# A change to a kernel

A Trainium2 kernel in Tile for eight cores. Each change is traced through the code before it is run; then its result is given, and at the end why.

## The inputs

From the reference program:

~~~python
kernel_name = 'mk_adaln_d2_jaxref_r4_6d753e'
~~~

The reference program's inputs, by name, type and shape, before any split over the cores:

~~~text
L0_attn_X: bfloat16 [2, 2048, 256]
L0_attn_W_q: bfloat16 [256, 256]
L0_attn_W_k: bfloat16 [256, 256]
L0_attn_W_v: bfloat16 [256, 256]
L0_attn_W_o: bfloat16 [256, 256]
L0_ffn_gate_w: bfloat16 [8, 256]
L0_ffn_expert_w: bfloat16 [8, 256, 256]
L0_c: bfloat16 [2, 256]
L0_wmod: bfloat16 [256, 1536]
L1_attn_key: bfloat16 [512, 4, 256]
L1_attn_value: bfloat16 [512, 4, 256]
L1_attn_u_w: bfloat16 [512, 256]
L1_attn_u_b: bfloat16 [512]
L1_attn_v_w: bfloat16 [512, 256]
L1_attn_v_b: bfloat16 [512]
L1_attn_o_w: bfloat16 [256, 512]
L1_attn_o_b: bfloat16 [256]
L1_attn_pos: bfloat16 [8, 511]
L1_attn_zero: bfloat16 [8, 1]
L1_attn_neg: bfloat16 [8, 511]
L1_ffn_ln_w: bfloat16 [256]
L1_ffn_Wg: bfloat16 [256, 8]
L1_ffn_bg: bfloat16 [8]
L1_ffn_W1a: bfloat16 [8, 256, 1024]
L1_ffn_b1a: bfloat16 [8, 1024]
L1_ffn_W1b: bfloat16 [8, 256, 1024]
L1_ffn_b1b: bfloat16 [8, 1024]
L1_ffn_W2: bfloat16 [8, 1024, 256]
L1_ffn_b2: bfloat16 [8, 256]
L1_c: bfloat16 [2, 256]
L1_wmod: bfloat16 [256, 1536]
~~~

## The kernel

This version passes the check below.

~~~python
import contextlib
import numpy as np
import ml_dtypes
import concourse.bass as bass
import concourse.tile as tile
from concourse import mybir
from concourse.kernels.custom_comms.mesh import tile_mesh_allgather_device, tile_mesh_alltoall_device
F32 = mybir.dt.float32
BF = mybir.dt.bfloat16
AF = mybir.ActivationFunctionType
OP = mybir.AluOpType
AX = mybir.AxisListType
RG = [list(range(8))]
NPBF = ml_dtypes.bfloat16
def input_shard_spec():
    hg = ("core_b", "hbm")
    return {
        "L0_attn_W_q": (hg, None),
        "L0_attn_W_k": (hg, None),
        "L0_attn_W_v": (hg, None),
    }
def _consts():
    perm = np.zeros((64, 3 * 128 + 64), np.float32)
    for h in range(4):
        for d in range(16):
            src = 16 * h + d
            rot_src = 16 * h + (d ^ 1)
            sgn = -1.0 if d % 2 == 0 else 1.0
            perm[src, 32 * h + d] = 1.0
            perm[rot_src, 32 * h + 16 + d] = sgn
            for r in range(2):
                perm[src, 128 + 32 * h + 16 * r + d] = 1.0
                perm[rot_src, 256 + 32 * h + 16 * r + d] = sgn
    perm[:, 384:] = np.eye(64)
    theta = 10000.0 ** (-2.0 * np.arange(8, dtype=np.float32) / 16)
    ang = np.arange(2048, dtype=np.float32)[None, :] * theta[:, None].astype(np.float32)
    cos, sin = np.cos(ang), np.sin(ang)
    tq = np.zeros((128, 2048), np.float32)
    tck = np.zeros((128, 2048), np.float32)
    tsk = np.zeros((128, 2048), np.float32)
    for h in range(4):
        for d in range(16):
            tq[32 * h + d] = cos[d // 2]
            tq[32 * h + 16 + d] = sin[d // 2]
            for r in range(2):
                tck[32 * h + 16 * r + d] = cos[d // 2]
                tsk[32 * h + 16 * r + d] = sin[d // 2]
    rope = np.stack([tq, tck, tsk], 1)
    ident = np.eye(128, dtype=np.float32)
    tri = (np.arange(128)[None, :] >= np.arange(128)[:, None]).astype(np.float32)
    tri4 = np.concatenate([tri, tri], 1)
    ones = np.ones((128, 128), np.float32)
    zz = np.zeros((128, 128), np.float32)
    c128 = np.concatenate([ident, tri4, ones, zz, ident, zz], 1)
    sel = np.zeros((8, 8 * 128 + 512), np.float32)
    for e in range(8):
        sel[e, e * 128 : (e + 1) * 128] = 1.0
        sel[e, 1024 + e * 64 : 1024 + (e + 1) * 64] = 1.0
    neg = -1e30 * (np.arange(128)[None, :] > np.arange(128)[:, None]).astype(np.float32)
    hsel = np.repeat(np.eye(4, dtype=np.float32), 32, 0)
    gd = np.concatenate([neg, neg.T, hsel], 1)
    rev = np.tile(8.0 - np.arange(8, dtype=np.float32), (128, 4))
    return perm, rope, c128, sel, rev, gd
def kernel(tc, ins, outs):
    nc = tc.nc
    V, S, G, T = nc.vector, nc.scalar, nc.gpsimd, nc.tensor
    out = outs[0]
    perm_np, rope_np, c128_np, sel_np, rev_np, gd_np = _consts()
    perm_d = nc.inline_tensor(perm_np.astype(NPBF), name="perm_c")
    rope_d = nc.inline_tensor(rope_np.astype(NPBF), name="rope_c")
    c128_d = nc.inline_tensor(c128_np.astype(NPBF), name="c128_c")
    sel_d = nc.inline_tensor(sel_np.astype(NPBF), name="sel_c")
    gd_d = nc.inline_tensor(gd_np.astype(NPBF), name="gd_c")
    rev_d = nc.inline_tensor(rev_np[:, :16].copy(), name="rev_c")
    pid_d = nc.inline_tensor((np.arange(8) // 4).astype(np.float32).reshape(8, 1), name="pid_c")
    pid = nc.sync.partition_id()
    with contextlib.ExitStack() as es:
        cp = es.enter_context(tc.sbuf_pool(name="cp", bufs=1))
        ps = es.enter_context(tc.psum_pool(name="ps", bufs=4))
        po = es.enter_context(tc.psum_pool(name="po", bufs=3))
        wk = es.enter_context(tc.sbuf_pool(name="wkb", bufs=1))
        ea = contextlib.ExitStack()
        ap = ea.enter_context(tc.sbuf_pool(name="ap", bufs=1))
        wa_ = ea.enter_context(tc.sbuf_pool(name="wka", bufs=2))
        def big(shape, dt=F32):
            return ps.tile(shape, dt, tag="S", name="psS")
        def gen(shape, dt=F32):
            return po.tile(shape, dt, tag="g", name="psG")
        def ld(eng, shape, src, name, dt=BF, pool=None):
            t = (pool or cp).tile(shape, dt, name=name)
            eng.dma_start(t[:], src)
            return t
        def bc(ap2, shape):
            return ap2.rearrange("p (a o) -> p a o", o=1).broadcast_to(shape)
        X = ins["L0_attn_X"]
        xb = X[bass.ds(pid // 4, 1)].rearrange("b (t p) d -> p (b t) d", p=128)
        def slot(tag, n=6144):
            return cp.tile([128, n], BF, tag=tag, name=tag)
        bh = slot("slot_bh", 8192)
        batch_x = bh[:, 0:4096].rearrange("p (a b) -> p a b", a=16)
        hT = bh[:, 4096:8192].rearrange("p (a b) -> p a b", a=2)
        rope = slot("slot_rope")[:, :].rearrange("p (a b) -> p a b", a=3)
        wmall = slot("slot_wm")
        wts = slot("slot_wts")
        wmv = [ins[f"L{l}_wmod"].rearrange("(k p) f -> p k f", p=128) for l in range(2)]
        cT = [ap.tile([128, 2, 2], BF, name=f"cT{l}") for l in range(2)]
        wm = [wmall[:, 3072 * l : 3072 * l + 3072].rearrange("p (a b) -> p a b", a=2) for l in range(2)]
        nc.sync.dma_start(batch_x[:, 0:4, :], xb[:, 0:4, :])
        for l in range(2):
            for b in range(2):
                nc.scalar.dma_start(cT[l][:, :, b : b + 1], ins[f"L{l}_c"][b].rearrange("(k p o) -> p k o", p=128, o=1))
        nc.gpsimd.dma_start(wm[0][:, :, 0:512], wmv[0][:, :, 0:512])
        c128 = ld(nc.sync, [128, 896], c128_d[:, :], "c128")
        wq = ld(nc.gpsimd, [64, 256], ins["L0_attn_W_q"][:, :], "wq", pool=ap)
        wkk = ld(nc.gpsimd, [64, 256], ins["L0_attn_W_k"][:, :], "wkk", pool=ap)
        wv = ld(nc.gpsimd, [64, 256], ins["L0_attn_W_v"][:, :], "wv", pool=ap)
        perm = ld(nc.sync, [64, 448], perm_d[:, :], "perm", pool=ap)
        gd = ld(nc.gpsimd, [128, 260], gd_d[:, :], "gd", pool=ap)
        pidp = ap.tile([128, 1], F32, name="pidp")
        nc.sync.dma_start(pidp[:], pid_d[bass.ds(pid, 1), :].to_broadcast([128, 1]))
        nc.sync.dma_start(rope[:, :, 0:512], rope_d[:, :, 0:512])
        for q in range(1, 4):
            nc.sync.dma_start(batch_x[:, 4 * q : 4 * q + 4, :], xb[:, 4 * q : 4 * q + 4, :])
            nc.sync.dma_start(rope[:, :, q * 512 : (q + 1) * 512], rope_d[:, :, q * 512 : (q + 1) * 512])
        nc.sync.dma_start(wm[0][:, :, 512:1536], wmv[0][:, :, 512:1536])
        nc.sync.dma_start(wm[1], wmv[1])
        xo = cp.tile([128, 2, 2, 256], BF, name="xo")
        xr = X.rearrange("b (j r p) d -> r p j b d", j=2, r=8)
        for j in range(2):
            nc.sync.dma_start(xo[:, j], xr[bass.ds(pid, 1)][0, :, j])
        sel = ld(nc.sync, [8, 1536], sel_d[:, :], "sel")
        wo = ld(nc.sync, [128, 2, 256], ins["L0_attn_W_o"].rearrange("(k p) d -> p k d", p=128), "wo", pool=ap)
        gw = ld(nc.sync, [8, 256], ins["L0_ffn_gate_w"][:, :], "gw", pool=ap)
        ew = wts[:, 0:4096].rearrange("p (e k h) -> p e k h", e=8, k=2)
        nc.sync.dma_start(ew, ins["L0_ffn_expert_w"].rearrange("e (k p) h -> p e k h", p=128))
        rev = ld(nc.sync, [128, 2, 8], rev_d[:, :].rearrange("p (a b) -> p a b", a=2), "rev", F32)
        uw = wts[:, 4096:5120].rearrange("p (k h) -> p k h", k=4)
        nc.sync.dma_start(uw, ins["L1_attn_u_w"].rearrange("(k p) h -> p k h", p=128))
        vw = wts[:, 5120:6144].rearrange("p (k h) -> p k h", k=4)
        nc.sync.dma_start(vw, ins["L1_attn_v_w"].rearrange("(k p) h -> p k h", p=128))
        ow = ld(nc.sync, [128, 2, 512], ins["L1_attn_o_w"].rearrange("(k p) h -> p k h", p=128), "ow", pool=ap)
        rows = ap.tile([16, 128], BF, name="rows")
        nc.sync.dma_start(rows[0:4], ins["L1_attn_u_b"].rearrange("(m p) -> m p", p=128))
        nc.sync.dma_start(rows[4:8], ins["L1_attn_v_b"].rearrange("(m p) -> m p", p=128))
        nc.sync.dma_start(rows[8:10], ins["L1_ffn_ln_w"].rearrange("(m p) -> m p", p=128))
        zpn = ap.tile([8, 3], BF, name="zpn")
        nc.sync.dma_start(zpn[:, 0:1], ins["L1_attn_zero"][:, :])
        nc.sync.dma_start(zpn[:, 1:2], ins["L1_attn_pos"][:, 0:1])
        nc.sync.dma_start(zpn[:, 2:3], ins["L1_attn_neg"][:, 0:1])
        ob = ld(nc.sync, [1, 256], ins["L1_attn_o_b"].rearrange("(o f) -> o f", o=1), "ob")
        bg = ld(nc.sync, [1, 8], ins["L1_ffn_bg"].rearrange("(o f) -> o f", o=1), "bg")
        wg = ld(nc.sync, [128, 2, 8], ins["L1_ffn_Wg"].rearrange("(k p) e -> p k e", p=128), "wg")
        b1 = ap.tile([128, 128], BF, name="b1")
        nc.sync.dma_start(b1[0:64], ins["L1_ffn_b1a"].rearrange("e (m p) -> (e m) p", p=128))
        nc.sync.dma_start(b1[64:128], ins["L1_ffn_b1b"].rearrange("e (m p) -> (e m) p", p=128))
        b2 = ld(nc.sync, [8, 256], ins["L1_ffn_b2"][:, :], "b2")
        w1a, w1b, w2 = [], [], []
        def load_expert(e, t):
            w1a.append(t[:, 0:2048].rearrange("p (k f) -> p k f", k=2))
            w1b.append(t[:, 2048:4096].rearrange("p (k f) -> p k f", k=2))
            w2.append(t[:, 4096:6144].rearrange("p (k f) -> p k f", k=8))
            nc.sync.dma_start(w1a[e], ins["L1_ffn_W1a"][e].rearrange("(k p) f -> p k f", p=128))
            nc.sync.dma_start(w1b[e], ins["L1_ffn_W1b"][e].rearrange("(k p) f -> p k f", p=128))
            nc.sync.dma_start(w2[e], ins["L1_ffn_W2"][e].rearrange("(k p) f -> p k f", p=128))
        ident = c128[:, 0:128]
        tri2 = c128[:, 128:384].rearrange("p (a b) -> p a b", a=2)
        ones = c128[:, 384:512]
        def idpad(k):
            return c128[:, 640 - 128 * k : 896 - 128 * k]
        half = cp.tile([128, 4], F32, name="half")
        V.memset(half[:], 0.5)
        econ = cp.tile([128, 2], F32, name="econ")
        V.memset(econ[:], float(np.e))
        mhalf = cp.tile([128, 4], F32, name="mhalf")
        V.memset(mhalf[:], -0.5)
        order = es.enter_context(contextlib.ExitStack())
        order.enter_context(tc.manual_schedule(engines={mybir.EngineType.DVE}))
        def ln_apply(dst, src, n, wkp, nm):
            for _ in ln_steps(dst, src, n, wkp, nm):
                pass
        def ln_steps(dst, src, n, wkp, nm):
            st = wkp.tile([128, n, 6], F32, name=f"st{nm}")
            mv = wkp.tile([128, n, 2], F32, name=f"mv{nm}")
            rs = wkp.tile([128, n], F32, name=f"rs{nm}")
            for i in range(n):
                V.bn_stats(st[:, i, :], src[:, i, :])
                V.bn_aggr(mv[:, i, :], st[:, i, :])
            V.tensor_scalar(rs[:], mv[:, :, 1], 1e-5, None, OP.add)
            G.tensor_tensor(rs[:], rs[:], mhalf[:, 0:n], OP.pow)
            yield 0
            for i in range(n):
                V.tensor_scalar(dst[:, i, :], src[:, i, :], mv[:, i, 0:1], rs[:, i : i + 1], OP.subtract, OP.mult)
        xns, lns = {}, {}
        def ln_stats(q):
            xns[q] = wa_.tile([128, 4, 256], BF, name="xn", bufs=2)
            lns[q] = ln_steps(xns[q], batch_x[:, 4 * q : 4 * q + 4, :], 4, wa_, "a")
            next(lns[q])
        def ln_finish(q):
            for _ in lns[q]:
                pass
        ln_stats(0)
        sil = []
        for l in range(2):
            th = ap.tile([128, 2, 2], F32, name=f"th{l}")
            S.activation(th[:], cT[l][:], AF.Tanh, scale=0.5)
            sf = ap.tile([128, 2, 2], F32, name=f"sf{l}")
            cf = ap.tile([128, 2, 2], F32, name=f"cf{l}")
            V.tensor_scalar(cf[:], cT[l][:], 0.5, None, OP.mult)
            V.scalar_tensor_tensor(sf[:], th[:], 1.0, cf[:], OP.add, OP.mult)
            sh = ap.tile([128, 2, 2], BF, name=f"sh{l}")
            V.tensor_copy(sh[:], sf[:])
            sl = ap.tile([128, 2, 2], BF, name=f"sl{l}")
            V.tensor_sub(sl[:], sf[:], sh[:])
            sil.append((sh, sl))
        modT = [cp.tile([128, 12, 2], F32, name=f"modT{l}") for l in range(2)]
        def mods(l, c0, c1):
            pm = gen([128, 12, 2])
            for ch in range(c0, c1):
                n = 0
                for k in range(2):
                    for part in sil[l]:
                        T.matmul(pm[:, ch, :], lhsT=wm[l][:, k, ch * 128 : (ch + 1) * 128], rhs=part[:, k, :],
                                 start=(n == 0), stop=(n == 3))
                        n += 1
            V.tensor_copy(modT[l][:, c0:c1, :], pm[:, c0:c1, :])
            for ch in (2, 8):
                if c0 <= ch < c1:
                    V.tensor_scalar(modT[l][:, ch : ch + 2, :], modT[l][:, ch : ch + 2, :], 1.0, None, OP.add)
            for ch in (4, 10):
                if c0 <= ch < c1:
                    g = modT[l][:, ch : ch + 2, :]
                    sgn = ap.tile([128, 2, 2], F32, name=f"sgn{l}{ch}")
                    mag = ap.tile([128, 2, 2], F32, name=f"mag{l}{ch}")
                    V.tensor_scalar(sgn[:], g, 0.0, 2.0, OP.is_ge, OP.mult)
                    V.tensor_scalar(mag[:], g, -1.0, 0.25, OP.mult, OP.max)
                    V.tensor_tensor(mag[:], mag[:], g, OP.max)
                    V.scalar_tensor_tensor(g, sgn[:], 1.0, mag[:], OP.subtract, OP.mult)
        mods(0, 0, 4)
        dm = ap.tile([128, 4], F32, name="dm")
        ma = ap.tile([128, 4], F32, name="ma")
        V.tensor_sub(dm[:], modT[0][:, 0:4, 1], modT[0][:, 0:4, 0])
        V.scalar_tensor_tensor(ma[:], dm[:], pidp[:, 0:1], modT[0][:, 0:4, 0], OP.mult, OP.add)
        wqT = ap.tile([128, 2, 448], BF, name="wqT")
        for k in range(2):
            pw = gen([128, 448])
            T.matmul(pw[:, 0:128], lhsT=wq[:, k * 128 : (k + 1) * 128], rhs=perm[:, 0:128], start=True, stop=True)
            T.matmul(pw[:, 128:384], lhsT=wkk[:, k * 128 : (k + 1) * 128], rhs=perm[:, 128:384], start=True, stop=True)
            T.matmul(pw[:, 384:448], lhsT=wv[:, k * 128 : (k + 1) * 128], rhs=perm[:, 384:448], start=True, stop=True)
            S.copy(wqT[:, k, :], pw[:])
        ln_finish(0)
        ln_stats(1)
        qT = ap.tile([128, 2048], BF, name="qT")
        kTm = ap.tile([128, 4, 2048], BF, name="kTm")
        fb = ap.tile([128, 8, 64], BF, name="fb")
        nm = ap.tile([128, 2, 16, 4], F32, name="nm")
        for lo in (512, 1024, 1536):
            G.memset(kTm[:, :, lo : lo + 512], 0.0)
        va = ap.tile([128, 16, 4, 17], BF, name="va")
        G.memset(va[:, :, :, 16:17], 1.0)
        for lo, hi in ((0, 512),):
            for h in range(4):
                S.copy(kTm[:, h, lo:hi].rearrange("p (a b) -> p a b", b=128), c128[:, 512:640].rearrange("p (o f) -> p o f", o=1).broadcast_to([128, (hi - lo) // 128, 128]))
        snd = [cp.tile([128, 8, 64], BF, name=f"snd{j}") for j in range(2)]
        rcv = [cp.tile([128, 8, 64], BF, name=f"rcv{j}") for j in range(2)]
        pnorm = {}
        def stage_a(q):
            sl = slice(q * 512, (q + 1) * 512)
            xn = xns[q]
            pts = []
            for k in range(2):
                pt = gen([128, 512], BF)
                for i in range(4):
                    T.transpose(pt[:, i * 128 : (i + 1) * 128], xn[:, i, k * 128 : (k + 1) * 128], ident)
                pts.append(pt)
            for k in range(2):
                if q == 0:
                    S.activation(hT[:, k, sl], pts[k][:], AF.Identity, bias=ma[:, k : k + 1], scale=ma[:, 2 + k : 3 + k])
                else:
                    V.tensor_scalar(hT[:, k, sl], pts[k][:], ma[:, 2 + k : 3 + k], ma[:, k : k + 1], OP.mult, OP.add)
            yield 1.8
            k1 = wa_.tile([128, 512], F32, name="k1", bufs=1)
            k2 = wa_.tile([128, 512], F32, name="k2", bufs=1)
            for r, dst in ((1, k1), (2, k2), (0, None)):
                pq = gen([128, 512])
                for k in range(2):
                    T.matmul(pq[:], lhsT=wqT[:, k, 128 * r : 128 * r + 128], rhs=hT[:, k, sl], start=(k == 0), stop=(k == 1))
                V.tensor_mul(dst[:] if dst is not None else qT[:, sl], pq[:], rope[:, r, sl])
                if r == 2:
                    kc = wa_.tile([128, 512], BF, name="kc", bufs=2)
                    V.tensor_add(kc[:], k1[:], k2[:])
                yield 0.6
            pv = gen([128, 4, 64])
            for i in range(4):
                t = 4 * q + i
                for k in range(2):
                    T.matmul(pv[:, i, :], lhsT=hT[:, k, t * 128 : (t + 1) * 128], rhs=wqT[:, k, 384:448], start=(k == 0), stop=(k == 1))
            if q == 0:
                S.copy(va[:, 4 * q : 4 * q + 4, :, 0:16], pv[:].rearrange("p i (h d) -> p i h d", h=4))
            else:
                V.tensor_copy(va[:, 4 * q : 4 * q + 4, :, 0:16], pv[:].rearrange("p i (h d) -> p i h d", h=4))
            for h in range(4):
                V.tensor_copy(kTm[32 * h : 32 * h + 32, h, sl], kc[32 * h : 32 * h + 32, :])
            ready_a.add(q)
            if q < 3:
                ln_finish(q + 1)
            if q < 2:
                ln_stats(q + 2)
            if q == 1:
                G.memset(fb[:], 0.0)
            sqs = []
            for src in (qT[:, sl], kc[:]):
                sq = wa_.tile([128, 512], BF, name="sq", bufs=2)
                V.tensor_mul(sq[:], src, src)
                sqs.append(sq)
            yield 2.6
            pn = gen([128, 2, 4, 4])
            for i in range(2):
                for t in range(4):
                    T.matmul(pn[:, i, t, :], lhsT=sqs[i][:, t * 128 : (t + 1) * 128], rhs=gd[:, 256:260], start=True, stop=True)
            V.tensor_copy(nm[:, :, 4 * q : 4 * q + 4, :], pn[:])
            yield 0.8
        def guard():
            nx = ap.tile([128, 2, 4], BF, name="nx")
            V.tensor_reduce(nx[:], nm[:].rearrange("p i t h -> p i h t"), AX.X, OP.max)
            yield 0.6
            pn = gen([4, 2, 128], BF)
            for i in range(2):
                T.transpose(pn[:, i, :], nx[:, i, :], ident)
            n2 = ap.tile([4, 2], F32, name="n2")
            V.tensor_reduce(n2[:], pn[:], AX.X, OP.max)
            npd = ap.tile([4, 1], BF, name="npd")
            V.tensor_tensor(npd[:], n2[:, 0:1], n2[:, 1:2], OP.mult)
            yield 1.2
            pn = gen([128, 1])
            T.matmul(pn[:], lhsT=ones[0:4, :], rhs=npd[:], start=True, stop=True)
            okf = ap.tile([128, 1], F32, name="okf")
            V.tensor_scalar(okf[:], pn[:], 2.0 * 16.0 * 3600.0, None, OP.is_le)
            flg = ap.tile([128, 1], mybir.dt.int32, name="flg")
            V.tensor_scalar(flg[:], okf[:], -1.0, 1.0, OP.mult, OP.add)
            flags.append(flg)
            yield 0.6
        def true_max(qc):
            mn = wa_.tile([128, 4, 4], BF, name="mn", bufs=1)
            mc = wa_.tile([128, 5], F32, name="mc")
            pt = gen([4, 512], BF)
            for i in range(4):
                qt = 4 * qc + i
                for h in range(4):
                    nch = qt // 4 + 1
                    for c in range(nch):
                        nk = min(512, (qt + 1) * 128 - 512 * c)
                        sp = gen([128, 512])
                        full = nk - 128 if c == nch - 1 else nk
                        qs = qT[:, qt * 128 : (qt + 1) * 128]
                        if full:
                            T.matmul(sp[:, 0:full], lhsT=qs, rhs=kTm[:, h, 512 * c : 512 * c + full], start=True, stop=True)
                        if full < nk:
                            T.matmul(sp[:, full:nk], lhsT=qs, rhs=kTm[:, h, qt * 128 : (qt + 1) * 128], start=True, stop=False)
                            T.matmul(sp[:, full:nk], lhsT=ident, rhs=gd[:, 0:128], start=False, stop=True)
                        V.tensor_reduce(mc[:, c : c + 1], sp[:, 0:nk], AX.X, OP.max)
                    V.tensor_reduce(mc[:, 4:5], mc[:, 0:nch], AX.X, OP.max)
                    V.tensor_scalar(mn[:, i, h : h + 1], mc[:, 4:5], -1.0, None, OP.mult)
                T.transpose(pt[:, i * 128 : (i + 1) * 128], mn[:, i, :], ident)
            mT = wa_.tile([4, 512], BF, name="mTq", bufs=1)
            V.tensor_copy(mT[:], pt[:])
            return mT
        LAG = 3
        def attn(chunks, mTs=None, dsts=None, done=None):
            pend = []
            o = {}
            def pv(item):
                qc, kt, h, q0, pT, first, last = item
                if first:
                    o[qc] = gen([128, 4, 4, 17]) if mTs else po.tile([128, 4, 4, 17], F32, tag="o", name="psO", bufs=1)
                for qt in range(q0, 4 * qc + 4):
                    T.matmul(o[qc][:, qt - 4 * qc, h, :], lhsT=pT[:, (qt - q0) * 128 : (qt - q0 + 1) * 128], rhs=va[:, kt, h, :],
                             start=(first and qt == q0), stop=(kt == qt), skip_group_check=True)
                if last:
                    rc = wa_.tile([128, 4, 4], F32, name="rc")
                    V.reciprocal(rc[:], o[qc][:, :, :, 16])
                    dst = dsts[qc // 2]
                    for i in range(4):
                        V.tensor_tensor(dst[:, (qc % 2) * 4 + i, :].rearrange("p (h d) -> p h d", h=4), o[qc][:, i, :, 0:16],
                                        bc(rc[:, i, :], [128, 4, 16]), OP.mult)
                    if done:
                        done(qc)
            for qc in chunks:
                mT = mTs(qc) if mTs else None
                n = 4 * qc + 4
                for kt in range(n):
                    q0 = max(kt, 4 * qc)
                    w = (4 * qc + 4 - q0) * 128
                    for h in range(4):
                        sp = gen([128, 512]) if mTs else big([128, 512])
                        diag = kt >= 4 * qc
                        if diag:
                            T.matmul(sp[:, 0:128], lhsT=ident, rhs=gd[:, 128:256], start=True, stop=False, skip_group_check=True)
                        T.matmul(sp[:, 0:w], lhsT=kTm[:, h, kt * 128 : (kt + 1) * 128], rhs=qT[:, q0 * 128 : q0 * 128 + w],
                                 start=not diag, stop=(mT is None), skip_group_check=True)
                        if mT is not None:
                            T.matmul(sp[:, 0:w], lhsT=sel[0:4, h * 128 : (h + 1) * 128], rhs=mT[:, 512 - w : 512], start=False, stop=True,
                                     skip_group_check=True)
                        pT = wa_.tile([128, 512], BF, tag="pTf" if mTs else "pT", name="pT", bufs=2 if mTs else 6)
                        S.activation(pT[:, 0:w], sp[:, 0:w], AF.Exp, scale=0.25)
                        pend.append((qc, kt, h, q0, pT, kt == 0 and h == 0, kt == n - 1 and h == 3))
                        if len(pend) > LAG:
                            pv(pend.pop(0))
                        yield None
            while pend:
                pv(pend.pop(0))
        def exchange(j):
            tile_mesh_alltoall_device(tc, rcv[j][:], snd[j][:], replica_groups=RG)
        def tr_group(blocks, dst):
            n = len(blocks)
            c = dst.shape[-1]
            for i in range(0, n, 8):
                g = min(8, n - i)
                pt = gen([128, 8, c], BF)
                for q in range(g):
                    blk = blocks[i + q]
                    r = blk.shape[0]
                    T.transpose(pt[:, q, :], blk, ident[0:r, 0:r])
                V.tensor_copy(dst[:, i : i + g, :], pt[:, 0:g, :])
                yield 1.2
        woT = cp.tile([128, 4, 128], BF, name="woT")
        ewT = cp.tile([128, 32, 128], BF, name="ewT")
        uwT = cp.tile([128, 8, 128], BF, name="uwT")
        vwT = cp.tile([128, 8, 128], BF, name="vwT")
        owT = cp.tile([128, 8, 128], BF, name="owT")
        gwT = cp.tile([128, 2, 8], BF, name="gwT")
        rT = cp.tile([128, 10], F32, name="rT")
        rTh = cp.tile([128, 10], F32, name="rTh")
        b1T = cp.tile([128, 2, 8, 8], F32, name="b1T")
        mixd = cp.tile([128, 4, 3, 128], BF, name="mixd")
        mbc = [cp.tile([128, 6, 2, 256], BF, name=f"mbc{l}") for l in range(2)]
        def prep_bcast(l, c):
            dgs = []
            for b in range(2):
                for k in range(2):
                    dg = wa_.tile([128, 128], BF, name="dg", bufs=8)
                    V.tensor_scalar(dg[:], ident, modT[l][:, 2 * c + k, b : b + 1], None, OP.mult)
                    dgs.append(dg)
            yield 1.8
            pg = gen([128, 2, 256])
            for b in range(2):
                for k in range(2):
                    T.matmul(pg[:, b, k * 128 : (k + 1) * 128], lhsT=ones, rhs=dgs[2 * b + k][:], start=True, stop=True)
            V.tensor_copy(mbc[l][:, c], pg[:])
        def prep0():
            yield from tr_group([wo[:, ke, kd * 128 : (kd + 1) * 128] for kd in range(2) for ke in range(2)], woT[:])
            marks.add("p_wo")
            yield from tr_group([gw[:, k * 128 : (k + 1) * 128] for k in range(2)], gwT[:])
            mods(0, 4, 12)
            yield 1.5
            for c in (2, 3, 4):
                yield from prep_bcast(0, c)
            marks.add("p_bc0")
            yield from prep_bcast(0, 5)
            marks.add("p_bc0b")
            yield from tr_group([ew[:, e, kf, kh * 128 : (kh + 1) * 128] for e in range(8) for kh in range(2) for kf in range(2)], ewT[:])
            marks.add("p_ew")
        def prep1():
            mods(1, 0, 12)
            yield 1.5
            for c in (0, 1):
                yield from prep_bcast(1, c)
            marks.add("p_bc1")
            yield from tr_group([vw[:, m, kh * 128 : (kh + 1) * 128] for kh in range(2) for m in range(4)], vwT[:])
            yield from tr_group([uw[:, m, kh * 128 : (kh + 1) * 128] for kh in range(2) for m in range(4)], uwT[:])
            pt = gen([128, 10], BF)
            T.transpose(pt[:], rows[0:10, :], ident[0:10, 0:10])
            V.tensor_copy(rT[:], pt[:])
            V.tensor_scalar(rTh[:], rT[:], 0.5, None, OP.mult)
            marks.add("p_uv")
            yield from prep_bcast(1, 2)
            marks.add("p_bc1b")
            pc = gen([128, 4, 3])
            for m in range(4):
                T.matmul(pc[:, m, :], lhsT=sel[:, 1024 + m * 128 : 1024 + (m + 1) * 128], rhs=zpn[:], start=True, stop=True)
            coef = ap.tile([128, 4, 3], F32, name="coef")
            V.tensor_copy(coef[:], pc[:])
            for m in range(4):
                for j in range(3):
                    V.tensor_scalar(mixd[:, m, j, :], ident, coef[:, m, j : j + 1], None, OP.mult)
            yield 1.0
            marks.add("p_mix")
            yield from tr_group([ow[:, me, kf * 128 : (kf + 1) * 128] for kf in range(4) for me in range(2)], owT[:])
            marks.add("p_ow")
            for c in (3, 4, 5):
                yield from prep_bcast(1, c)
            pt = gen([128, 128], BF)
            T.transpose(pt[:], b1[:], ident)
            V.tensor_copy(b1T[:].rearrange("p a b c -> p (a b c)"), pt[:])
        marks = set()
        sides = []
        clock = [0.0]
        def step_side(sd):
            g = sd[1]
            try:
                r = next(g)
            except StopIteration:
                sides.remove(sd)
                return
            if isinstance(r, str):
                sd[2] = r
            else:
                sd[0] = clock[0] + r
        def run_ready():
            for sd in list(sides):
                n = 0
                while sd in sides and sd[0] <= clock[0] and n < 20:
                    if sd[2] is not None:
                        if sd[2] not in marks:
                            break
                        sd[2] = None
                    step_side(sd)
                    n += 1
        def advance():
            live = [sd for sd in sides if sd[2] is None or sd[2] in marks]
            assert live, [sd[2] for sd in sides]
            clock[0] = max(clock[0], min(sd[0] for sd in live))
            run_ready()
        def add_side(g, delay=0.0):
            sides.append([clock[0] + delay, g, None])
        def flush(key=None):
            while sides and (key is None or key not in marks):
                advance()
        def load_some(items):
            for e, tag, n in items:
                load_expert(e, slot(tag, n))
        ready_a = set()
        flags = []
        def ln_mod(src, l, cs, nm):
            h = wk.tile([128, 2, 256], BF, name=f"h{nm}")
            yield from ln_steps(h, src, 2, wk, "b")
            V.tensor_mul(h[:], h[:], mbc[l][:, cs + 1])
            V.tensor_add(h[:], h[:], mbc[l][:, cs])
            return h
        def evac(j, d, p):
            if j == 0:
                V.tensor_copy(d, p)
            else:
                S.copy(d, p)
        def transp_pe(h):
            pt = gen([128, 2, 256], BF)
            for k in range(2):
                for b in range(2):
                    T.transpose(pt[:, k, b * 128 : (b + 1) * 128], h[:, b, k * 128 : (k + 1) * 128], ident)
            return pt
        def meansq(h):
            ss = wk.tile([128, 2], F32, name="ss")
            junk = wk.tile([128, 256], BF, name="junk")
            for b in range(2):
                V.scalar_tensor_tensor(junk[:], h[:, b, :], 1.0 / 256, h[:, b, :], OP.mult, OP.mult, accum_out=ss[:, b : b + 1])
            return ss
        def first_max(lg, nm):
            mx = wk.tile([128, 2], F32, name=f"mx{nm}")
            V.tensor_reduce(mx[:], lg[:], AX.X, OP.max)
            msk = wk.tile([128, 2, 8], F32, name=f"msk{nm}")
            V.tensor_tensor(msk[:], lg[:], bc(mx[:], [128, 2, 8]), OP.is_ge)
            V.tensor_mul(msk[:], msk[:], rev[:])
            m2 = wk.tile([128, 2], F32, name=f"m2{nm}")
            V.tensor_reduce(m2[:], msk[:], AX.X, OP.max)
            oh = wk.tile([128, 2, 8], F32, name=f"oh{nm}")
            V.tensor_tensor(oh[:], rev[:], bc(m2[:], [128, 2, 8]), OP.is_equal)
            return mx, oh
        dres = {}
        def chain(j):
            pt = gen([128, 2, 256], BF)
            for k in range(2):
                for b in range(2):
                    T.transpose(pt[:, k, b * 128 : (b + 1) * 128], rcv[j][:, 4 * b + 2 * k : 4 * b + 2 * k + 2, :], ident)
            aT = wk.tile([128, 2, 256], BF, name="aT")
            evac(j, aT[:], pt[:])
            yield 1.0
            if j == 0:
                yield "p_wo"
            pj = gen([128, 2, 256])
            for b in range(2):
                for k in range(2):
                    T.matmul(pj[:, b, :], lhsT=aT[:, k, b * 128 : (b + 1) * 128], rhs=woT[:, 2 * k : 2 * k + 2, :], start=(k == 0), stop=(k == 1))
            if j == 0:
                yield "p_bc0"
            x1 = wk.tile([128, 2, 256], F32, name="x1")
            V.tensor_mul(x1[:], pj[:], mbc[0][:, 2])
            V.tensor_add(x1[:], x1[:], xo[:, j])
            h2 = yield from ln_mod(x1, 0, 3, "2")
            yield 5.5
            pt = transp_pe(h2)
            h2T = wk.tile([128, 2, 256], BF, name="h2T")
            evac(j, h2T[:], pt[:])
            yield 1.0
            pl = gen([128, 2, 8])
            for b in range(2):
                for k in range(2):
                    T.matmul(pl[:, b, :], lhsT=h2T[:, k, b * 128 : (b + 1) * 128], rhs=gwT[:, k, :], start=(k == 0), stop=(k == 1))
            lg = wk.tile([128, 2, 8], F32, name="lg0")
            V.tensor_copy(lg[:], pl[:])
            _, oh = first_max(lg, "a")
            ohb = wk.tile([128, 2, 8], BF, name="ohb")
            V.tensor_copy(ohb[:], oh[:])
            yield 2.0
            pm_ = gen([8, 256], BF)
            for b in range(2):
                T.transpose(pm_[:, b * 128 : (b + 1) * 128], ohb[:, b, :], ident)
            mT = wk.tile([8, 256], BF, name="mT")
            V.tensor_copy(mT[:], pm_[:])
            yield 0.8
            if j == 0:
                yield "p_ew"
            pf = gen([128, 2, 256])
            pbs = {}
            def pb_(e):
                pbs[e] = gen([128, 256])
                T.matmul(pbs[e][:], lhsT=sel[:, e * 128 : (e + 1) * 128], rhs=mT[:], start=True, stop=True)
            hes = {}
            pb_(0)
            for b in range(2):
                for k in range(2):
                    T.matmul(pf[:, b, :], lhsT=h2T[:, k, b * 128 : (b + 1) * 128], rhs=idpad(k), start=(b == 0 and k == 0), stop=False, skip_group_check=True)
            yield 0.3
            for e in range(9):
                if e < 8:
                    hes[e] = wk.tile([128, 2, 256], BF, name="he", bufs=3)
                    V.tensor_tensor(hes[e][:], h2T[:], pbs[e][:].rearrange("p (o f) -> p o f", o=1).broadcast_to([128, 2, 256]), OP.mult)
                if e < 7:
                    pb_(e + 1)
                if e > 0:
                    for b in range(2):
                        for k in range(2):
                            T.matmul(pf[:, b, :], lhsT=hes[e - 1][:, k, b * 128 : (b + 1) * 128], rhs=ewT[:, 4 * (e - 1) + 2 * k : 4 * (e - 1) + 2 * k + 2, :],
                                     start=False, stop=(e == 8 and k == 1), skip_group_check=True)
                yield 0.75
            x2 = wk.tile([128, 2, 256], F32, name="x2")
            if j == 0:
                yield "p_bc0b"
            V.tensor_mul(x2[:], pf[:], mbc[0][:, 5])
            V.tensor_add(x2[:], x2[:], x1[:])
            if j == 0:
                yield "p_bc1"
            h3 = yield from ln_mod(x2, 1, 0, "3")
            ms = meansq(h3)
            r = wk.tile([128, 2], F32, name="r3")
            G.tensor_tensor(r[:], ms[:], half[:, 0:2], OP.pow)
            yield 0
            V.tensor_scalar(r[:], r[:], 1e-8, None, OP.add)
            V.reciprocal(r[:], r[:])
            xq = wk.tile([128, 2, 256], BF, name="xq")
            for b in range(2):
                V.tensor_scalar(xq[:, b, :], h3[:, b, :], r[:, b : b + 1], None, OP.mult)
            base = wk.tile([128, 2, 256], F32, name="base")
            if j == 0:
                yield 3.0
                yield "p_bc1b"
            nc.gpsimd.tensor_mul(base[:], h3[:], mbc[1][:, 2])
            nc.gpsimd.tensor_add(base[:], base[:], x2[:])
            yield 5.0 if j == 0 else 8.0
            pt = transp_pe(xq)
            xqT = wk.tile([128, 2, 256], BF, name="xqT")
            evac(j, xqT[:], pt[:])
            yield 1.0
            if j == 0:
                yield "p_uv"
            uT = wk.tile([128, 4, 256], BF, name="uT", bufs=1)
            vT = wk.tile([128, 4, 256], BF, name="vT", bufs=1)
            for (dst, wT, boff) in ((vT, vwT, 4), (uT, uwT, 0)):
                for mp in range(2):
                    pu = gen([128, 2, 256])
                    th = wk.tile([128, 2, 256], BF, name="th")
                    av = wk.tile([128, 2, 256], BF, name="av")
                    for mm in range(2):
                        m = 2 * mp + mm
                        for k in range(2):
                            T.matmul(pu[:, mm, :], lhsT=wT[:, 4 * k + m, :], rhs=xqT[:, k, :], start=(k == 0), stop=(k == 1))
                    for mm in range(2):
                        m = 2 * mp + mm
                        if j == 0:
                            S.activation(th[:, mm, :], pu[:, mm, :], AF.Tanh, bias=rTh[:, boff + m : boff + m + 1], scale=0.5)
                            V.tensor_scalar(av[:, mm, :], pu[:, mm, :], rT[:, boff + m : boff + m + 1], None, OP.add)
                        else:
                            S.activation(dst[:, m, :], pu[:, mm, :], AF.Silu, bias=rT[:, boff + m : boff + m + 1])
                    if j == 0:
                        V.scalar_tensor_tensor(dst[:, 2 * mp : 2 * mp + 2, :], th[:], 1.0, av[:], OP.add, OP.mult)
                    yield 1.0
            uy = wk.tile([128, 4, 256], BF, name="uy", bufs=1)
            if j == 0:
                yield "p_mix"
            for mp in range(2):
                py = gen([128, 2, 256])
                for mm in range(2):
                    m = 2 * mp + mm
                    v0, v1 = vT[:, m, 0:128], vT[:, m, 128:256]
                    T.matmul(py[:, mm, 0:128], lhsT=mixd[:, m, 0, :], rhs=v0, start=True, stop=False)
                    T.matmul(py[:, mm, 0:128], lhsT=mixd[:, m, 2, :], rhs=v1, start=False, stop=True)
                    T.matmul(py[:, mm, 128:256], lhsT=mixd[:, m, 0, :], rhs=v1, start=True, stop=False)
                    T.matmul(py[:, mm, 128:256], lhsT=mixd[:, m, 1, :], rhs=v0, start=False, stop=True)
                V.scalar_tensor_tensor(uy[:, 2 * mp : 2 * mp + 2, :], py[:], 0.25 if j == 0 else 1.0, uT[:, 2 * mp : 2 * mp + 2, :], OP.mult, OP.mult)
                yield 0.6
            yield 0.6
            if j == 0:
                yield "p_ow"
            pz = gen([128, 2, 256])
            for b in range(2):
                for m in range(4):
                    T.matmul(pz[:, b, :], lhsT=uy[:, m, b * 128 : (b + 1) * 128], rhs=owT[:, 2 * m : 2 * m + 2, :], start=(m == 0), stop=False)
                T.matmul(pz[:, b, :], lhsT=ones[0:1, :], rhs=ob[:], start=False, stop=True)
            x3 = wk.tile([128, 2, 256], F32, name="x3", bufs=2)
            V.tensor_mul(x3[:], pz[:], mbc[1][:, 2])
            V.tensor_add(x3[:], x3[:], base[:])
            if j == 0:
                yield "prep"
            h4 = yield from ln_mod(x3, 1, 3, "4")
            ms = meansq(h4)
            r4 = wk.tile([128, 2], F32, name="r4")
            V.tensor_scalar(r4[:], ms[:], float(np.finfo(np.float32).eps), None, OP.add)
            G.tensor_tensor(r4[:], r4[:], mhalf[:, 0:2], OP.pow)
            yield 0
            xn = wk.tile([128, 2, 256], BF, name="xnm")
            for b in range(2):
                V.tensor_scalar(xn[:, b, :], h4[:, b, :], r4[:, b : b + 1], None, OP.mult)
            yield 8.5
            pt = transp_pe(xn)
            xmT = wk.tile([128, 2, 256], BF, name="xmT", bufs=2)
            for k in range(2):
                if j == 0:
                    V.tensor_scalar(xmT[:, k], pt[:, k], rT[:, 8 + k : 9 + k], None, OP.mult)
                else:
                    S.mul(xmT[:, k], pt[:, k], rT[:, 8 + k : 9 + k])
            dres[j] = [x3, xmT, None, None]
            marks.add(f"xm{j}")
            yield 1.2
            pl = gen([128, 2, 8])
            for b in range(2):
                for k in range(2):
                    T.matmul(pl[:, b, :], lhsT=xmT[:, k, b * 128 : (b + 1) * 128], rhs=wg[:, k, :], start=(k == 0), stop=False)
                T.matmul(pl[:, b, :], lhsT=ones[0:1, :], rhs=bg[:], start=False, stop=True)
            lg = wk.tile([128, 2, 8], F32, name="lg")
            V.tensor_copy(lg[:], pl[:])
            m1, oh1 = first_max(lg, "b")
            lgm = wk.tile([128, 2, 8], F32, name="lgm")
            V.scalar_tensor_tensor(lgm[:], oh1[:], -1e30, lg[:], OP.mult, OP.add)
            m2, oh2 = first_max(lgm, "c")
            df = wk.tile([128, 2], F32, name="df")
            V.tensor_sub(df[:], m2[:], m1[:])
            wa = wk.tile([128, 2], F32, name="wa")
            G.tensor_tensor(wa[:], econ[:], df[:], OP.pow)
            yield 0
            V.tensor_scalar(wa[:], wa[:], 1.0, None, OP.add)
            V.reciprocal(wa[:], wa[:])
            wb = wk.tile([128, 2], F32, name="wb")
            V.tensor_scalar(wb[:], wa[:], -1.0, 1.0, OP.mult, OP.add)
            we = wk.tile([128, 2, 8], F32, name="we", bufs=2)
            V.tensor_tensor(oh1[:], oh1[:], bc(wa[:], [128, 2, 8]), OP.mult)
            V.tensor_tensor(oh2[:], oh2[:], bc(wb[:], [128, 2, 8]), OP.mult)
            V.tensor_add(we[:], oh1[:], oh2[:])
            web = wk.tile([128, 2, 8], BF, name="web")
            V.tensor_copy(web[:], we[:])
            yield 5.5
            pm_ = gen([8, 256], BF)
            for b in range(2):
                T.transpose(pm_[:, b * 128 : (b + 1) * 128], web[:, b, :], ident)
            weT = wk.tile([8, 256], BF, name="weT")
            V.tensor_copy(weT[:], pm_[:])
            yield 0.8
            pa = gen([128, 2, 256])
            for b in range(2):
                T.matmul(pa[:, b, :], lhsT=weT[:, b * 128 : (b + 1) * 128], rhs=b2[:], start=True, stop=True)
            acc = wk.tile([128, 2, 256], F32, name="acc", bufs=2)
            evac(j, acc[:], pa[:])
            dres[j][2] = we
            dres[j][3] = acc
            marks.add(f"acc{j}")
        def moe(j):
            x3, xmT, _, _ = dres[j]
            hhs, pys = {}, {}
            def second(e, n):
                if n == 0:
                    pys[e] = po.tile([128, 2, 256], F32, tag="o", name="psY", bufs=1)
                b, f0 = n // 4, 2 * (n % 4)
                for f in (f0, f0 + 1):
                    T.matmul(pys[e][:, b, :], lhsT=hhs[e][:, f, b * 128 : (b + 1) * 128], rhs=w2[e][:, f, :], start=(f == 0), stop=(f == 7))
                if n == 7:
                    we, acc = dres[j][2], dres[j][3]
                    for b in range(2):
                        V.scalar_tensor_tensor(acc[:, b, :], pys[e][:, b, :], we[:, b, e : e + 1], acc[:, b, :], OP.mult, OP.add)
            todo = []
            for e in range(8):
                hhs[e] = bp.tile([128, 8, 256], BF, name="hh", bufs=3)
                for f in range(8):
                    fs = slice(f * 128, (f + 1) * 128)
                    pab = big([128, 2, 256])
                    for wi, w in enumerate((w1a[e], w1b[e])):
                        for k in range(2):
                            T.matmul(pab[:, wi, :], lhsT=w[:, k, fs], rhs=xmT[:, k, :], start=(k == 0), stop=(k == 1))
                    sa = bp.tile([128, 256], BF, name="sa", bufs=3)
                    S.activation(sa[:], pab[:, 0, :], AF.Silu, bias=b1T[:, 0, e, f : f + 1])
                    V.scalar_tensor_tensor(hhs[e][:, f, :], pab[:, 1, :], b1T[:, 1, e, f : f + 1], sa[:], OP.add, OP.mult)
                    todo.append((e, f))
                    if len(todo) > 10:
                        if f"acc{j}" not in marks:
                            yield f"acc{j}"
                        second(*todo.pop(0))
                    yield 0.79
            for it in todo:
                second(*it)
        ov = out.rearrange("b (j r p) d -> p b j r d", j=2, r=8)
        def emit(j):
            x3, _, _, acc = dres[j]
            x4 = bp.tile([128, 2, 256], BF, name="x4")
            V.tensor_mul(acc[:], acc[:], mbc[1][:, 5])
            V.tensor_add(x4[:], acc[:], x3[:])
            ev = bp.tile([128, 8, 2, 256], BF, name="ev")
            tile_mesh_allgather_device(tc, ev[:].rearrange("p r b d -> p r (b d)"), x4[:].rearrange("p b d -> p (b d)"), "R p f -> S p R f", replica_groups=RG)
            for b in range(2):
                nc.sync.dma_start(ov[:, b, j], ev[:, :, b, :])
        def load_some(items):
            for e, tag, n in items:
                load_expert(e, slot(tag, n))
        def weave_moe(j):
            for m in moe(j):
                if isinstance(m, str):
                    while m not in marks:
                        advance()
                else:
                    clock[0] += m
                run_ready()
        def run(g):
            for _ in g:
                pass
        run(stage_a(0))
        at = attn(range(4), None, snd)
        EARLY = 54
        def units(n):
            for _ in range(n):
                next(at)
        run(stage_a(1))
        units(16)
        run(stage_a(2))
        run(stage_a(3))
        run(guard())
        order.close()
        units(32)
        run(prep0())
        units(EARLY - 48)
        unsafe = nc.values_load(flags[0][0:1, 0:1], min_val=0, max_val=1)
        with tc.If(unsafe > 0):
            for qc in range(4):
                run(attn([qc], true_max, [snd[0], fb]))
        exchange(0)
        load_some([(0, "slot_w0", 6144), (1, "slot_rope", 6144), (2, "slot_bh", 8192)])
        run(prep1())
        load_some([(3, "slot_wm", 6144), (4, "slot_wts", 6144)])
        run(chain(0))
        for _ in at:
            pass
        V.copy_predicated(snd[1][:].rearrange("p a b -> p (a b)"), flags[0][:].broadcast_to([128, 512]), fb[:].rearrange("p a b -> p (a b)"))
        exchange(1)
        ea.close()
        bp = es.enter_context(tc.sbuf_pool(name="bp", bufs=1, reuse_waits="tile"))
        for e in range(5, 8):
            load_expert(e, bp.tile([128, 6144], BF, name=f"late{e}"))
        add_side(chain(1), 0.0)
        weave_moe(0)
        flush("xm1")
        emit(0)
        weave_moe(1)
        emit(1)
~~~

## The check

Each version is built for the chip and then run in the instruction-level simulator with its race detector on. The run must end, and the outputs must be finite and agree with the reference within bounds. A version can fail by a data race, a semaphore race, a deadlock, NaN or inf, wrong values, a read of memory that it has not written, or a refusal by the build. The simulator fills memory that was never written with NaN and refuses most reads of bytes that still belong to an earlier tile. Tile gives a tile its slot at its first write; tiles of one tag take their slots in the order in which the code first writes them, while other ready work may be reordered; a deadlock over slots is found when the kernel is built. The race detector takes semaphore waits and drains, with what follows from them, as order. Queue order serves between TensorE's matmuls and transposes, except in the row-tile case below; on another engine it does not order a compute instruction's write after an earlier compute instruction's read, whatever the distance. It also counts as data races, when nothing orders them, two engines on one PSUM bank and 32-partition quadrant, reads included; two matmuls from different row tiles of one tiling mode into one bank and quadrant; and two Pool instructions in which different Q7 cores both read or both write the same 16 partitions, the cores being counted from each operand's start partition. A wait on an engine's compute instruction covers its earlier compute instructions. Most reads of SBUF or PSUM bytes last written under another tensor's name are refused, padding included.

## Change 1, to the kernel above

~~~diff
--- before.py
+++ after.py
@@ -841,16 +841,19 @@
         order.close()
         units(32)
         run(prep0())
-        units(EARLY - 48)
         unsafe = nc.values_load(flags[0][0:1, 0:1], min_val=0, max_val=1)
         with tc.If(unsafe > 0):
             for qc in range(4):
                 run(attn([qc], true_max, [snd[0], fb]))
         exchange(0)
         load_some([(0, "slot_w0", 6144), (1, "slot_rope", 6144), (2, "slot_bh", 8192)])
-        run(prep1())
+        marks.update(("p_wo", "p_bc0", "p_ew", "p_bc0b"))
+        rest = prep1()
+        for r in chain(0):
+            while isinstance(r, str) and r not in marks:
+                if next(rest, None) is None:
+                    marks.add("prep")
         load_some([(3, "slot_wm", 6144), (4, "slot_wts", 6144)])
-        run(chain(0))
         for _ in at:
             pass
         V.copy_predicated(snd[1][:].rearrange("p a b -> p (a b)"), flags[0][:].broadcast_to([128, 512]), fb[:].rearrange("p a b -> p (a b)"))
~~~

### Trace

1. The diff, in order.
   - `units(EARLY - 48)` goes. It ran 6 more steps of `at`, touching `sp` in PSUM tag S, `pT`, the `psO` tile and `snd`.
   - `run(prep1())` goes.
   - `marks.update(("p_wo", "p_bc0", "p_ew", "p_bc0b"))` is added.
   - `rest = prep1()` is stepped from a loop over `chain(0)`. Both use PSUM tag g (3 slots) and SBUF tiles of `cp`; `chain(0)` also uses `wk`, and `prep1` uses `wa_`.
   - `run(chain(0))` moves ahead of the loads of experts 3 and 4 into slot_wm and slot_wts.

2. Hunk one, counts. `attn(range(4), None, snd)` yields once per (kt, h), with n = 4*qc+4. That gives 16 units for qc 0, 32 for qc 1, 48 for qc 2 and 64 for qc 3. `units(16)` plus `units(32)` makes 48 units, exactly all score/exp steps of qc 0 and qc 1.

3. Question: are the P·V products and the normalisation of qc 1 also emitted by unit 48? They trail the scores: `if len(pend) > LAG: pv(pend.pop(0))` with `LAG = 3`.
   - Units 1 to 3 append without a pop. Unit 4 pops item 1.
   - Unit 16 pops item 13, and unit 19 pops item 16. Item 16 is qc 0's last, so `snd[0][:, 0:4, :]` is written at unit 19.
   - Unit 48 pops item 45. The generator then stands at `yield None` with items 46, 47 and 48 in `pend`.
   - Item 48 is (kt 7, h 3) of qc 1, the one with `kt == n - 1 and h == 3`. It would be popped at unit 51.

4. Consequence. Only the `if last:` branch writes `dst[:, (qc % 2) * 4 + i, :]`. With qc = 1 and `dsts[qc // 2]` = `snd[0]`, these are rows 4 to 7. Before the change 54 units had run, past 51, so all eight rows were written. Now `exchange(0)` is emitted after unit 48 with rows 4 to 7 not yet written by `at`.

5. Question: does anything else write these rows earlier? `snd` comes from `cp.tile([128, 8, 64], BF, name=f"snd{j}")`, with no memset. `G.memset(fb[:], 0.0)` covers only `fb`. The `tc.If(unsafe > 0)` block does write `snd[0]` fully, through `[snd[0], fb]`, but only when the flag is 1. The flag is 0 while the product of the squared-norm maxima is at most 2·16·3600 = 115200, which `guard` intends as the ordinary case. The drawn inputs are not printed, but the existence of the fallback suggests it stays untaken.

6. Question: can Tile repair the order by dependencies? Tile tracks accesses in the order in which the code issues them. The all-to-all reads `snd[0][:]` first. The pv of item 48 comes later, in `for _ in at: pass`, after `chain(0)`. It is therefore a write after that read, which has to wait for the read. The exchange reads rows 4 to 7 of each partition as never-written bytes. The pool is `cp` with bufs=1 and no earlier write of these bytes is printed, so they hold the NaN fill or are refused.

7. Remaining places: the marks. `prep0` was run to its end by `run(prep0())`, so p_wo, p_bc0, p_bc0b and p_ew are already in `marks`; the update adds nothing. `prep1` yields only floats (1.5, 1.8, 1.2, 1.0), never None, so `next(rest, None) is None` is true only at exhaustion, when "prep" is added.
   - First trip: `chain(0)` yields "p_bc1", and `rest` advances through `mods(1, 0, 12)` and two `prep_bcast` calls.
   - Middle: "p_bc1b" comes after "p_uv" in `prep1`, so "p_uv" is already set when asked for.
   - Last: "prep" drains owT, `prep_bcast` 3 to 5 and `b1T`.

8. PSUM tag g. At each string yield that steps `rest` the chain has already consumed its g tiles: `pf` at the x2 multiply, `pt` by `evac`, `pu` by its activations and adds, `py` at the `uy` multiply, `pz` at the x3 multiply. `prep1` likewise holds no g tile across its own yields. No slot cycle shows.

9. Loads. wm[1] is read in `mods(1, 0, 12)`, and uw and vw in the `tr_group` calls, all before "prep". The refills of slot_wm and slot_wts are written after the loop, so they follow those reads. The hunk's reordering closes here.

10. Weighing. The interleaving looks sound. The removed six units leave LAG's three items behind, so half of `snd[0]` is sent unwritten whenever the fallback is not taken. Both sides are ordered by Tile, so a race is not what shows. The forecast is that the run stops on, or is reported for, the read of never-written memory in the exchange. NaN in `rcv[0]`, and from there in the output, is the same fault's second face.

Verdict before the run: it reads memory that it has not written, or goes out of bounds (chance of passing: 3 in 100).

### Result

The version read memory that it had not written, or went out of bounds.

~~~text
concourse.bass_interp.WorkerFailure: Worker process crashed during simulation: 2 (exit code 1), 4 (exit code 1)
Worker 2 raised RuntimeError: Attempt to read data for sbuf tensor snd0_293 (id: 63) accessed memory that's uninitialized
(The other workers' errors are in this exception's `raised`, and on stderr.)
~~~

## Trying a fix

Steps 3 to 6 found this fault: `snd0_293` in the message is `snd[0]`, whose rows 4 to 7 are unwritten when `exchange(0)` reads it. Workers 2 and 4 are named. Item 48 is popped at unit 51, so `LAG` more units must precede the `tc.If` block.

~~~diff
--- before.py
+++ after.py
@@ -842,4 +842,5 @@
         units(32)
         run(prep0())
+        units(LAG)
         unsafe = nc.values_load(flags[0][0:1, 0:1], min_val=0, max_val=1)
         with tc.If(unsafe > 0):
~~~

With 51 units, item 48 is popped and all eight rows of `snd[0]` are written before the fallback and the exchange. Three items stay pending, as before the change, within the six `pT` slots, and no new tile is added. The main risk is a second fault in the interleaving of `prep1` with `chain(0)`; its marks precede each use, and neither generator holds a tag g tile where they alternate. A pass is likely. Chance of passing: 88 in 100.

The patched version passed the check.

The pass confirms that `LAG` more units supply the missing rows: 48 plus 3 reaches 51. The patch cures the fault by moving a write ahead of its read, not by quieting the check; the patched version was not run on a chip. It gives up three of the six steps that the change had moved behind the exchange. The interleaving of `prep1` with `chain(0)` passed together with this patch. No other place needs mending.

## Why change 1 failed

The rule that decides the case comes from the check: memory that was never written may as a rule not be read. Before the change the six extra units carried `at` to unit 54, past the pop of chunk 1's last item, so the send had a full source.

The position before `tc.If(unsafe > 0)` matters too. Emitted after it, the ordinary result would overwrite rows 4 to 7 in a run that had taken the fallback.

A chip would be harmed (not run): by the code, with the fallback not taken, the exchange would send whatever those bytes held as attention output.

The trace in hindsight. The decisive step was 3, which holds. Two details are false, though neither touches the fault. Step 7 has "prep" drain owT, but the chain's earlier `yield "p_mix"` has already run that `tr_group`, so "prep" drains only the rest of `prep_bcast` 3 to 5 and `b1T`. Step 5 compares one product with 115200, but `guard` first sums the four heads' products through `ones[0:4, :]`.

Step 5 rested on a guess, "the existence of the fallback suggests it stays untaken", since the inputs are not printed; the result supports it for the workers that failed, as the taken arm would have filled `snd[0]`. Step 6 left open whether the bytes "hold the NaN fill or are refused"; the run refused them. Steps 7 to 9 passed the interleaving of `prep1` with `chain(0)`; the patched version keeps it, so the simulator bears that verdict out, though nothing there speaks for a chip.

To carry over. When a change trims the steps taken from a generator whose writes trail by a fixed lag, add the lag to the last needed item and check that the consumer is emitted after that step.
